# A change to a kernel

A Trainium2 kernel in raw Bass. Each change is traced through the code before it is run; then its result is given, and at the end why.

## The inputs

From the reference program:

~~~python
kernel_name = 'mk_xattn_seq_d1_seqx_r2_59d396'
~~~

The reference program's inputs, by name, type and shape:

~~~text
x: float32 [16, 100, 640]
ctx_768: float32 [16, 722, 384]
L0_xattn_Wq: float32 [640, 640]
L0_xattn_Wk: float32 [384, 640]
L0_xattn_Wv: float32 [384, 640]
L0_xattn_Wq_ca: float32 [4, 640]
L0_xattn_Wk_ca: float32 [384, 640]
L0_xattn_Wv_ca: float32 [384, 640]
L0_xattn_Wout: float32 [640, 640]
L0_xattn_b_out: float32 [640]
~~~

## The kernel

This version passes the check below. Parts that the changes do not touch are left out, as marked.

~~~python
from contextlib import ExitStack
import concourse.bass as bass
from concourse import mybir
F32 = mybir.dt.float32
F32R = mybir.dt.float32r
ALU = mybir.AluOpType
ACT = mybir.ActivationFunctionType
AX = mybir.AxisListType
B, S, H = 16, 100, 640
HEADS = 8
D = H // HEADS
C = 384
T = 4
KEYS = 722 - T
NT = B * S
R = HEADS * S
HT = HEADS * T
ST = 3 * HT
SCALE = float(D) ** -0.5
CT = C // 128
FT = H // 128
KT = 6
KP = (KEYS + KT - 1) // KT
KPAD = KT * KP
HALF = KPAD // 2
RH = R // 2
GT = 4 * S
STK = 3 * D // 2
EX = STK - D
SLOTS = 4
def pieces(f):
    found = []
    for h in range(HEADS):
        lo, hi = max(128 * f, D * h), min(128 * (f + 1), D * (h + 1))
        if lo < hi:
            found.append((h, lo - D * h, lo - 128 * f, hi - lo))
# ... lines 37 to 45 left out
def raw(ap):
    return ap.bitcast(F32)
# ... lines 48 to 50 left out
def products(a, b):
    return ((a[0], b[0]), (a[0], b[1]), (a[1], b[0]))
def build(nc, x, xT, encT, encN, caT, asel, Wq, WqT, Wk, Wv, WqcaBD, Wkca, Wvca, Wout, bout, out):
    q_d = nc.dram_tensor("q_split", [2, H, NT], F32R).ap()
    g_d = nc.dram_tensor("g_split", [2, HT, NT], F32R).ap()
    v2_d = nc.dram_tensor("v2_split", [2, B, T, H], F32R).ap()
    m_d = nc.dram_tensor("m_split", [2, B, D, HEADS, HT], F32R).ap()
    hs_d = nc.dram_tensor("hs_all", [H, NT], F32).ap()
    with ExitStack() as keep:
        Wv_s = [keep.enter_context(nc.sbuf_tensor(f"Wv_{p}", [128, CT, H], F32R)) for p in "hl"]
        ident = keep.enter_context(nc.sbuf_tensor("ident", [128, 128], F32))
        headmask = keep.enter_context(nc.sbuf_tensor("headmask", [ST, HEADS], F32))
        wk_keep = keep.enter_context(nc.sbuf_tensor("Wk_keep", [128, 2 * CT * H], F32R))
        eT_keep = keep.enter_context(nc.sbuf_tensor("encT_keep", [128, 2 * CT * KEYS], F32R))
        Wk_s = [wk_keep[:, p * CT * H:(p + 1) * CT * H].rearrange("p (c n) -> p c n", c=CT) for p in range(2)]
        Wo_s = [t[:, 0:FT * H].rearrange("p (c n) -> p c n", c=FT) for t in (wk_keep, eT_keep)]
        eT_s = [eT_keep[:, p * CT * KEYS:(p + 1) * CT * KEYS].rearrange("p (c k) -> p c k", c=CT) for p in range(2)]
        prepare(nc, Wk_s, Wv_s, eT_s, ident, headmask, xT, encT, caT, Wq, WqT, Wk, Wv, WqcaBD, Wkca, Wvca,
                q_d, g_d, v2_d, m_d)
        attend(nc, Wk_s, Wv_s, Wo_s, eT_s, ident, headmask, x, encT, encN, asel, Wout, q_d, g_d, v2_d, m_d, hs_d)
        project_out(nc, Wo_s, x, bout, hs_d, out)
def prepare(nc, Wk_s, Wv_s, eT_s, ident, headmask, xT, encT, caT, Wq, WqT, Wk, Wv, WqcaBD, Wkca, Wvca,
            q_d, g_d, v2_d, m_d):
    with ExitStack() as ctx:
        def sb(name, shape, dt=F32):
            return ctx.enter_context(nc.sbuf_tensor(name, shape, dt))
        def pair(name, shape):
            return [sb(f"{name}_{p}", shape, F32R) for p in "hl"]
        def sem(name):
            return ctx.enter_context(nc.semaphore(name))
# ... lines 81 to 83 left out
        wq, wg = pair("wq", [128, FT, H]), pair("wg", [128, FT, HT])
        ca_s, wkca, wvca = pair("caT", [128, CT, B * T]), pair("Wkca", [128, CT, H]), pair("Wvca", [128, CT, H])
# ... lines 86 to 88 left out
        items = {
# ... lines 90 to 96 left out
            "Wv": (tiled(Wv), [w[:, :, :] for w in Wv_s]),
# ... lines 98 to 100 left out
        done = {n: k + 1 for k, n in enumerate(order)}
        raws = [sb(f"raw{j}", [128, CT * KEYS]) for j in range(RING)]
        xraw, xs = sb("xT_raw", [128, FT, GT]), pair("xT", [128, FT, GT])
        qs, gs = pair("q", [128, FT, GT]), pair("g", [HT, GT])
        hraw = [sb(f"WqT_raw{j}", [D, H]) for j in range(2)]
        wqT = [pair(f"WqT{j}", [D, H]) for j in range(2)]
        M = [pair(f"M{j}", [D, B, HEADS, T]) for j in range(2)]
        k2T, v2 = pair("k2T", [D, HEADS, B * T]), pair("v2", [B * T, H])
        credit = sb("credit", [1, 1])
        ps = [ctx.enter_context(nc.psum_tensor(f"psq{j}", [128, 512], F32)) for j in range(NP)]
        psw = [ctx.enter_context(nc.psum_tensor(f"psw{j}", [128, 512], F32)) for j in range(2)]
# ... lines 112 to 127 left out
        with nc.Block() as block:
            @block.sync
            def _(sp):
# ... lines 131 to 137 left out
                def load_head(h, j):
                    sp.dma_start(hraw[j][:, :], WqT[bass.ds(h * D, D), :]).then_inc(s_hraw[j], 16)
                def store_q(g):
                    wait_apart(sp, s_qlo, NP * g + NP, s_pass)
                    for p in range(2):
                        sp.dma_start(raw(tiled(q_d[p])[:, :, bass.ds(g * GT, GT)]),
                                     raw(qs[p][:, :, :])).then_inc(s_qst, 16)
                        sp.dma_start(raw(g_d[p][:, bass.ds(g * GT, GT)]), raw(gs[p][:, :])).then_inc(s_qst, 16)
                def store_m(h, j):
                    wait_apart(sp, s_mlo, h + 1, s_pass)
                    for p in range(2):
                        dst = m_d[p][:, :, bass.ds(h, 1), :].rearrange("b d o n -> d b (o n)")
                        sp.dma_start(raw(dst), raw(M[j][p][:, :, :, :].rearrange("d b a t -> d b (a t)")))\
# ... lines 151 to 165 left out
                for p in range(2):
                    sp.dma_start(raw(v2_d[p].rearrange("b t n -> (b t) n")), raw(v2[p][:, :])).then_inc(s_v2st, 16)
# ... lines 168 to 187 left out
            def _(pool):
# ... lines 189 to 195 left out
                for k in range(3):
                    block = headmask[k * HT:(k + 1) * HT, :]
                    for op in (dict(base=0, pattern=[[-T, HEADS]], channel_multiplier=1),
                               dict(base=T - 1, pattern=[[T, HEADS]], channel_multiplier=-1)):
# ... lines 200 to 205 left out
            def ps_m(j):
                return psw[j][0:D, :].rearrange("d (a b t) -> d a b t", a=HEADS, b=B)
            def output(j, p):
                return qs[p][:, j, :] if j < FT else gs[p][:, :]
            def ps_output(j):
                return ps[j][0:(128 if j < FT else HT), 0:GT]
            @block.scalar
            def _(act):
                def high(n):
                    k = order.index(n)
                    act.wait_ge(s_raw[k % RING], 16 * (k // RING + 1))
                    nc.scalar.activation(items[n][1][0], rawview(n), ACT.Copy).then_inc(s_hi, 1)
                def x_high(g, cs=range(FT), first=False):
# ... lines 219 to 221 left out
                    for c in cs:
                        nc.scalar.activation(xs[0][:, c, :], xraw[:, c, :], ACT.Copy).then_inc(s_xhi, 1)
                def q_high(g, first=False):
                    if not first:
                        act.wait_ge(s_qst, 16 * STORES * g)
                    for j in range(NP):
                        act.wait_ge(s_q, NP * g + j + 1)
                        nc.scalar.activation(output(j, 0), ps_output(j), ACT.Copy, scale=SCALE).then_inc(s_qhi, 1)
                def head_high(h, g, j, first=False):
# ... lines 231 to 233 left out
                    nc.scalar.activation(wqT[j][0][:, :], hraw[j][:, :], ACT.Copy).then_inc(s_hhi, 1)
                def m_high(h, g, j):
                    act.wait_ge(s_m, h + 1)
                    act.wait_ge(s_mst, 1 + 64 * (g - 1))
                    nc.scalar.activation(m_view(j, 0), ps_m(j), ACT.Copy).then_inc(s_mhi, 1)
                high("Wq0")
                x_high(0, range(0, 3), first=True)
                high("Wq1")
                x_high(0, range(3, FT), first=True)
                for n in ("Wg", "caT", "Wkca", "Wvca"):
                    high(n)
# ... lines 245 to 247 left out
                nc.scalar.activation(k2T[0][:, :, :], psw[0][0:D, :].rearrange("d (h n) -> d h n", h=HEADS),
                                     ACT.Copy, scale=SCALE).then_inc(s_k2hi, 1)
                for j in range(2):
                    act.wait_ge(s_v2, j + 1)
                    nc.scalar.activation(v2[0][:, j * 320:(j + 1) * 320], psw[1 - j][0:B * T, 0:320],
                                         ACT.Copy).then_inc(s_v2hi, 1)
                high("Wk")
                high("Wv")
                head_high(0, 0, 0, first=True)
                head_high(1, 0, 1, first=True)
                def group(g, last=False):
                    q_high(g)
                    if last:
                        high("enc")
# ... lines 262 to 272 left out
            def _(dve):
# ... lines 274 to 303 left out
                nc.vector.scalar_tensor_tensor(out=k2T[1][:, :, :].rearrange("d h n -> d (h n)"), in0=psw[0][0:D, :],
                                               scalar=SCALE, in1=k2T[0][:, :, :].rearrange("d h n -> d (h n)"),
                                               op0=ALU.mult, op1=ALU.subtract).then_inc(s_k2lo, 1)
                for j in range(2):
                    cols = slice(j * 320, (j + 1) * 320)
                    dve.wait_ge(s_v2hi, j + 1)
                    nc.vector.tensor_tensor(v2[1][:, cols], psw[1 - j][0:B * T, 0:320], v2[0][:, cols],
# ... lines 311 to 330 left out
            def _(pe):
                def queries(g, first=False):
                    for j in range(NP):
# ... lines 334 to 338 left out
                        for c in range(FT):
# ... lines 340 to 344 left out
                            for a, b in products(w, xs):
                                mm = pe.matmul(ps_output(j), a, b[:, c, :], start=(n == 0), stop=(n == 3 * FT - 1))
                                n += 1
                        mm.then_inc(s_q, 1)
                def m_head(h, j, first=False):
# ... lines 350 to 354 left out
                    for h1 in range(HEADS):
                        for n, (w, k) in enumerate(products(wqT[j], k2T)):
                            mm = pe.matmul(psw[j][0:D, h1 * B * T:(h1 + 1) * B * T], w[:, h1 * D:(h1 + 1) * D],
                                           k[:, bass.ds(h, 1), :].rearrange("d o n -> d (o n)"),
                                           start=(n == 0), stop=(n == 2))
                    mm.then_inc(s_m, 1)
                queries(0, first=True)
                pe.wait_ge(s_lo, done["Wkca"])
                for h in range(HEADS):
                    n = 0
                    for c in range(CT):
                        for w, a in products(wkca, ca_s):
                            mm = pe.matmul(psw[0][0:D, h * B * T:(h + 1) * B * T], w[:, c, h * D:(h + 1) * D],
                                           a[:, c, :], start=(n == 0), stop=(n == 3 * CT - 1))
                            n += 1
                mm.then_inc(s_k2, 1)
                pe.wait_ge(s_lo, done["Wvca"])
                for j in range(2):
# ... lines 373 to 375 left out
                    for c in range(CT):
                        for a, w in products(ca_s, wvca):
                            mm = pe.matmul(psw[1 - j][0:B * T, 0:320], a[:, c, :], w[:, c, j * 320:(j + 1) * 320],
                                           start=(n == 0), stop=(n == 3 * CT - 1))
                            n += 1
                    mm.then_inc(s_v2, 1)
# ... lines 382 to 390 left out
def attend(nc, Wk_s, Wv_s, Wo_s, eT_s, ident, headmask, x, encT, encN, asel, Wout, q_d, g_d, v2_d, m_d, hs_d):
    with ExitStack() as ctx:
        def sb(name, shape, dt=F32):
            return ctx.enter_context(nc.sbuf_tensor(name, shape, dt))
        def pair(name, shape):
            return [sb(f"{name}_{p}", shape, F32R) for p in "hl"]
        def sem(name):
            return ctx.enter_context(nc.semaphore(name))
        PRING = 3
        PARTS = CT
        KQ = KT // PARTS
        encT_raw, enc_raw = sb("encT_raw", [128, CT * KEYS]), sb("enc_raw", [128, KT * C])
        rawT = encT_raw[:, :].rearrange("p (c k) -> p c k", c=CT)
        rawN = enc_raw[0:KP, :].rearrange("p (k c) -> p k c", k=KT)
        eT = eT_s
        eN = pair("encN", [KP, KT, C])
        kT = [pair(f"kT{j}", [128, KEYS]) for j in range(2)]
# ... lines 408 to 414 stand in the diff
        xr, xs = sb("x_raw", [S, H]), pair("x", [S, H])
        ar, As = sb("a_raw", [ST, S]), sb("a", [ST, S], F32R)
# ... lines 417 to 423 stand in the diff
        P2x3 = sb("P2x3", [S, 3, HEADS, T])
        P2T = sb("P2T", [ST, S], F32R)
        st1 = sb("st1", [S, 3, HEADS])
        st2 = sb("st2", [S, 3, HEADS])
        hs1T = [[PT[p][0:D, 0:4, (7 - half) * S:(8 - half) * S] for half in range(2)] for p in range(2)]
# ... lines 429 to 435 stand in the diff
            c2max c2sub c2sum c2inv c2norm p2lo ready wohi wolo passed_sp passed_pool
            encThi encT encNhi encN gbd ahi a xhi xlo v2bd""".split()
        s = {n: sem("s_" + n) for n in names}
        s_lift = [sem(f"s_lift{f}") for f in range(FT)]
        score_slot = [0, 1, 1, 0, 0, 1, 0, 0]
        k_slot = [1, 1, 0, 0, 1]
        def tile_in(h):
            return psS[score_slot[h]][0:S, :, 0:HALF]
        def without_overlap(t, n):
            whole = t[0:n, :, :]
            w = KEYS // 2
            step = list(list(d) for d in whole.ap)
            return bass.AP(whole.tensor, whole.offset, [step[0], [512 + HALF - w, 2], [1, w]])
        def wo_part(k):
            return slice(0, 3) if k == 0 else slice(3, FT)
# ... lines 451 to 456 stand in the diff
            @block.sync
            def _(sp):
                def free(name, n, first):
                    if not first:
                        wait_apart(sp, s[name], n, s["passed_sp"])
                def load_q(b, first=False):
                    free("scores", HEADS * b, first)
                    for p in range(2):
                        q3 = q_d[p].rearrange("(h d) n -> d h n", d=D)[:, :, bass.ds(b * S, S)]
                        sp.dma_start(raw(qst[p][0:D, :, :]), raw(q3)).then_inc(s["qin"], 16)
                        qh = q_d[0].rearrange("(h d) n -> d h n", d=D)[p * EX:(p + 1) * EX, :, bass.ds(b * S, S)]
                        sp.dma_start(raw(qst[p][D:STK, :, :]), raw(qh)).then_inc(s["qin"], 16)
                def load_encT(b, first=False):
                    free("encT", PARTS * (b - 1), first)
                    sp.dma_start(rawT[:, :, :], encT[bass.ds(b, 1)].rearrange("o (c p) k -> p (o c) k", p=128))\
                      .then_inc(s["rawT"], 16)
                def load_ga(b, first=False):
                    free("gbd", b, first)
                    for k, p in enumerate((0, 1, 0)):
                        sp.dma_start(raw(g[k * HT:(k + 1) * HT, :]), raw(g_d[p][:, bass.ds(b * S, S)]))\
                          .then_inc(s["gin"], 16)
                    free("a", b, first)
                    sp.dma_start(ar[:, :], asel[bass.ds(b, 1)].rearrange("o p j -> (o p) j")).then_inc(s["ain"], 16)
                def load_x(b, first=False):
                    free("xlo", b, first)
                    sp.dma_start(xr[:, :], x[bass.ds(b, 1)].rearrange("o p j -> (o p) j")).then_inc(s["xin"], 16)
# ... lines 483 to 489 stand in the diff
                    sp.dma_start(rawN[:, :, :], encN[bass.ds(b, 1)].rearrange("o (k p) c -> p (o k) c", p=KP))\
                      .then_inc(s["rawN"], 16)
                def lift(b, f, heads=range(HEADS), first=False):
                    wait_apart(sp, s["klo"], FT * b + f + 1, s["passed_sp"])
                    for h, r0, a0, n in pieces(f):
                        if h not in heads:
                            continue
                        if h >= SLOTS or not first:
                            wait_apart(sp, s["scores"], HEADS * b + h + 1 - SLOTS, s["passed_sp"])
                        j = h % SLOTS
                        high = kT[f % 2][0][a0:a0 + n, :].rearrange("p (o k) -> p o k", o=1)
                        sp.dma_start(raw(kst[r0:r0 + n, :, j, :]), raw(high.to_broadcast([n, 2, KEYS])))\
                          .then_inc(s_lift[f], 16)
                        for p, r, m in low_pieces(r0, n):
                            sp.dma_start(raw(kst[D + r - EX * p:D + r - EX * p + m, p, j, :]),
                                         raw(kT[f % 2][1][a0 + r - r0:a0 + r - r0 + m, :])).then_inc(s_lift[f], 16)
                def load_v2(b):
                    for k, p in enumerate((0, 0, 1)):
                        src = v2_d[p][bass.ds(b, 1)].to_broadcast([HEADS, T, H])
                        sp.dma_start(raw(v2[k * HT:(k + 1) * HT, :]), raw(src)).then_inc(s["v2in"], 16)
                def store_hs(b, half):
                    wait_apart(sp, s["hs"], 2 * b + half + 2, s["passed_sp"])
                    dst = hs_d.rearrange("(a h d) n -> a d h n", a=2, d=D)[half][:, :, bass.ds(b * S, S)]
                    sp.dma_start(dst, hs[:, :].rearrange("d (h n) -> d h n", h=4)).then_inc(s["hsout"], 16)
# ... lines 514 to 520 left out
                def batch(i, first=False, last=False):
# ... lines 522 to 531 left out
                    if not first:
                        wait_apart(sp, s["hsp"], 2 * i, s["passed_sp"])
# ... lines 534 to 553 left out
                sp.wait_ge(s["hsout"], 1 + 16 * 2 * B)
            @block.gpsimd
            def _(pool):
                def spread_g(b, first=False):
                    pool.wait_ge(s["gin"], 48 * b + 48)
                    if not first:
                        pool.wait_ge(s["b2s"], 2 * b)
                    nc.gpsimd.tensor_tensor(
                        gbd[:, :, :], g[:, :].rearrange("p (o j) -> p o j", o=1).to_broadcast([ST, HEADS, S]),
                        headmask[:, :].rearrange("p (h o) -> p h o", o=1).to_broadcast([ST, HEADS, S]),
                        ALU.mult).then_inc(s["gbd"], 1)
                    pool.wait_ge(s["gbd"], b + 1)
                    wait_apart(pool, s["ain"], 16 * b + 16, s["passed_pool"])
                    nc.gpsimd.tensor_copy(As[:, :], ar[:, :]).then_inc(s["ahi"], 1)
                    pool.wait_ge(s["ahi"], b + 1)
                    low = slice(2 * HT, ST)
                    nc.gpsimd.tensor_tensor(As[low, :], ar[low, :], As[low, :], ALU.subtract).then_inc(s["a"], 1)
                    pool.wait_ge(s["a"], b + 1)
                def split_x(b, first=False):
                    wait_apart(pool, s["xin"], 16 * b + 16, s["passed_pool"])
# ... lines 574 to 579 left out
                def encT_low(b):
                    for c in range(PARTS):
                        pool.wait_ge(s["encThi"], PARTS * (b - 1) + c + 1)
                        nc.gpsimd.tensor_tensor(eT[1][:, c, :], rawT[:, c, :], eT[0][:, c, :],
                                                ALU.subtract).then_inc(s["encT"], 1)
                        pool.wait_ge(s["encT"], PARTS * (b - 1) + c + 1)
                def enc_low(b):
                    for c in range(PARTS):
                        ks = slice(c * KQ, (c + 1) * KQ)
                        pool.wait_ge(s["encNhi"], PARTS * b + c + 1)
                        nc.gpsimd.tensor_tensor(eN[1][:, ks, :], rawN[:, ks, :], eN[0][:, ks, :],
                                                ALU.subtract).then_inc(s["encN"], 1)
                        pool.wait_ge(s["encN"], PARTS * b + c + 1)
                def spread_v2(b):
                    pool.wait_ge(s["v2in"], 48 * b + 48)
                    v = v2[:, :].rearrange("p (h d) -> p h d", h=HEADS)
                    nc.gpsimd.tensor_tensor(
                        v, v, headmask[:, :].rearrange("p (h o) -> p h o", o=1).to_broadcast([ST, HEADS, D]),
# ... lines 598 to 610 left out
            def _(pe):
                def scores(i, h):
                    if h == 0:
                        pe.wait_ge(s["qin"], 64 * i + 64)
# ... lines 615 to 625 left out
                    for half in range(2):
                        k0 = half * (KEYS - HALF)
                        for p in range(2):
                            mm = pe.matmul(psS[score_slot[h]][0:S, half, 0:HALF], qst[p][:, h, :],
                                           kst[:, p, h % SLOTS, k0:k0 + HALF], start=(p == 0), stop=(p == 1))
                    mm.then_inc(s["scores"], 1)
                def keys(b, f, first=False):
# ... lines 633 to 644 left out
                    for half in range(2):
                        k0 = half * (KEYS - HALF)
                        j = 0
                        for c in range(CT):
                            for w, e in products(Wk_s, eT):
                                mm = pe.matmul(psS[k_slot[f]][:, half, 0:HALF], w[:, c, f * 128:(f + 1) * 128],
                                               e[:, c, k0:k0 + HALF], start=(j == 0), stop=(j == 3 * CT - 1))
                                j += 1
                    mm.then_inc(s["kp"], 1)
                def turn(i, h, first=False):
# ... lines 655 to 657 left out
                    if h in (0, 4) and not first:
                        pe.wait_ge(s["hs"], 2 * i + (h == 4))
                    for k in range(KT):
                        mm = pe.transpose(psT[0:KP, k // 3, (k % 3) * S:(k % 3 + 1) * S],
                                          P[h % PRING][:, k * KP:(k + 1) * KP], ident[0:S, 0:S])
                    mm.then_inc(s["pt"], 1)
                def context(i, u, first=False):
                    half, c = divmod(u, CT)
# ... lines 666 to 668 left out
                    if u == CT:
                        pe.wait_ge(s["ptlo"], HEADS * i + HEADS)
                    if u or not first:
                        pe.wait_ge(s["ulo"], 2 * CT * i + u)
                    j = 0
                    for k in range(KT):
                        for e, a in products(eN, PT):
                            mm = pe.matmul(psB[:, 1, 0:RH], e[:, k, c * 128:(c + 1) * 128],
                                           a[:, k, half * RH:(half + 1) * RH], start=(j == 0), stop=(j == 3 * KT - 1))
                            j += 1
                    mm.then_inc(s["u"], 1)
                def values(i, half, last=False):
                    pe.wait_ge(s["ulo"], 2 * CT * i + CT * (half + 1))
                    if half == 0:
                        pe.wait_ge(s["ptlo"], HEADS * i + HEADS)
                    elif not last:
# ... lines 685 to 699 stand in the diff
                        pe.wait_ge(s["gbd"], i + 1)
                        pe.wait_ge(s["a"], i + 1)
                        if not first:
                            pe.wait_ge(s["p2lo"], i)
                    else:
                        pe.wait_ge(s["b2sub"], 2 * i + 1)
                    pe.matmul(psB[0:S, 0, 0:RH], As[:, :],
                              gbd[:, 4 * half:4 * half + 4, :].rearrange("p h j -> p (h j)"),
                              start=True, stop=True).then_inc(s["b2s"], 1)
                def b2_turn(i, half):
# ... lines 710 to 713 left out
                    for h in range(4):
                        mm = pe.transpose(psB[0:S, 0, h * S:(h + 1) * S], P1[:, 4 * half + h, :], ident[0:S, 0:S])
                    mm.then_inc(s["b2t"], 1)
                def b2_values(i, half):
                    if half == 0:
                        pe.wait_ge(s["p1lo"], 2 * i + 2)
                        pe.wait_ge(s["xlo"], i + 1)
                    else:
                        pe.wait_ge(s["hs1lo"], 2 * i + 1)
                    for h in range(4):
                        hh = 4 * half + h
                        for j, (w, a) in enumerate(products(xs, P1T)):
                            mm = pe.matmul(psB[0:D, 0, h * S:(h + 1) * S],
                                           w[:, hh * D:(hh + 1) * D], a[:, hh, :], start=(j == 0), stop=(j == 2))
                    mm.then_inc(s["b2pv"], 1)
# ... lines 729 to 740 stand in the diff
                                 ident[0:S, 0:S]).then_inc(s["b2t2"], 1)
                def batch(i, first=False, last=False):
                    if not first:
                        context(i - 1, 3)
                    keys(i, 3)
                    if not first:
                        values(i - 1, 0)
                    scores(i, 2)
                    b2_turn(i, 0)
# ... lines 750 to 805 left out
            def _(act):
# ... lines 807 to 815 left out
                def pt_high(i, h):
                    act.wait_ge(s["pt"], HEADS * i + h + 1)
                    nc.scalar.activation(
                        PT[0][:, :, h * S:(h + 1) * S].rearrange("p (a k) n -> p a k n", a=2),
                        psT[0:KP, :, 0:3 * S].rearrange("p a (k n) -> p a k n", k=3), ACT.Copy).then_inc(s["pthi"], 1)
                def k_high(b, f, first=False):
# ... lines 822 to 826 left out
                    nc.scalar.activation(halves(kT[f % 2][0][:, :]), without_overlap(psS[k_slot[f]], 128),
                                         ACT.Copy).then_inc(s["khi"], 1)
                def encT_high(b, c):
                    if c == 0:
                        act.wait_ge(s["rawT"], 16 * b)
                    nc.scalar.activation(eT[0][:, c, :], rawT[:, c, :], ACT.Copy).then_inc(s["encThi"], 1)
                def enc_high(b, c):
                    if c == 0:
                        act.wait_ge(s["rawN"], 16 * b + 16)
                    ks = slice(c * KQ, (c + 1) * KQ)
                    nc.scalar.activation(eN[0][:, ks, :], rawN[:, ks, :], ACT.Copy).then_inc(s["encNhi"], 1)
                def u_high(i, u):
# ... lines 839 to 849 stand in the diff
                def b2_pt_high(i, half):
                    act.wait_ge(s["b2t"], 2 * i + half + 1)
                    nc.scalar.activation(P1T[0][:, 4 * half:4 * half + 4, :].rearrange("p h j -> p (h j)"),
                                         psB[0:S, 0, 0:RH], ACT.Copy).then_inc(s["p1hi"], 1)
                def b2_hs_high(i, half):
                    act.wait_ge(s["b2pv"], 2 * i + half + 1)
                    nc.scalar.activation(hs1T[0][half], psB[0:D, 0, 0:RH].rearrange("d (h n) -> d h n", h=4), ACT.Copy).then_inc(s["hs1hi"], 1)
                def b2_exp2(i):
                    act.wait_ge(s["c2sub"], i + 1)
                    nc.scalar.activation(P2[:, :, :], P2[:, :, :], ACT.Exp).then_inc(s["b2exp2"], 1)
                def b2_pt2_high(i):
                    act.wait_ge(s["b2t2"], i + 1)
                    nc.scalar.activation(P2T[:, :], psB[0:ST, 0, 0:S], ACT.Copy).then_inc(s["p2hi"], 1)
                def wo_high(k):
                    act.wait_ge(s[f"woin{k}"], 16)
                    nc.scalar.activation(Wo_s[0][:, wo_part(k), :], wo_raw(k), ACT.Copy).then_inc(s["wohi"], 1)
                def batch(i, first=False, last=False):
# ... lines 867 to 873 stand in the diff
                    if not first:
                        u_high(i - 1, 4)
                    pt_high(i, 1)
                    expo(i, 3)
                    b2_pt_high(i, 1)
                    k_high(i, 4)
                    if not last:
                        encT_high(i + 1, 0)
                    pt_high(i, 2)
                    if not last:
                        encT_high(i + 1, 1)
                    expo(i, 4)
                    if not first:
                        u_high(i - 1, 5)
                    pt_high(i, 3)
                    if not last:
                        encT_high(i + 1, 2)
                    b2_hs_high(i, 0)
# ... lines 892 to 899 stand in the diff
                    if not last:
                        k_high(i + 1, 0)
                    b2_hs_high(i, 1)
                    pt_high(i, 5)
                    expo(i, 7)
                    u_high(i, 0)
                    b2_exp2(i)
                    if not last:
                        k_high(i + 1, 1)
# ... lines 909 to 919 left out
                nc.scalar.activation(st2[:, 2, :], ident[0:S, 0:HEADS], ACT.Copy).then_inc(s["hsout"], 1)
                for f in range(3):
                    k_high(0, f, first=True)
                expo(0, 0, first=True)
                b2_exp(0)
                expo(0, 1, first=True)
                batch(0, first=True)
                with act.Fori(1, B - 1) as i:
                    batch(i)
# ... lines 929 to 939 stand in the diff
                    dve.wait_ge(s["scores"], HEADS * i + h + 1)
                    nc.vector.tensor_reduce(negmax[:, h:h + 1], tile_in(h), AX.XY, ALU.max,
                                            negate=True).then_inc(s["negmax"], 1)
                def norm(i, h):
                    dve.wait_ge(s["exp"], HEADS * i + h + 1)
                    nc.vector.reciprocal(inv[:, h:h + 1], total[:, h:h + 1]).then_inc(s["inv"], 1)
                    dve.wait_ge(s["inv"], HEADS * i + h + 1)
                    nc.vector.tensor_scalar(P[h % PRING][:, 0:KEYS], P[h % PRING][:, 0:KEYS], inv[:, h:h + 1],
                                            None, ALU.mult).then_inc(s["norm"], 1)
                def pt_low(i, h):
                    dve.wait_ge(s["pthi"], HEADS * i + h + 1)
                    o = [PT[p][:, :, h * S:(h + 1) * S].rearrange("p (a k) n -> p a k n", a=2) for p in range(2)]
# ... lines 952 to 964 stand in the diff
                    v = psB[0:S, 0, 0:RH].rearrange("p (h j) -> p h j", h=4)
                    hh = slice(4 * half, 4 * half + 4)
                    nc.vector.tensor_reduce(st1[:, 0, hh], v, AX.X, ALU.max, negate=True).then_inc(s["b2max"], 1)
                    dve.wait_ge(s["b2max"], 2 * i + half + 1)
                    nc.vector.tensor_tensor(
                        P1[:, hh, :], v, st1[:, 0, hh].rearrange("p (h o) -> p h o", o=1).to_broadcast([S, 4, S]),
                        ALU.add).then_inc(s["b2sub"], 1)
                def b2_norm(i):
                    dve.wait_ge(s["b2exp"], i + 1)
                    nc.vector.tensor_reduce(st1[:, 1, :], P1[:, :, :], AX.X, ALU.add).then_inc(s["b2sum"], 1)
# ... lines 975 to 977 left out
                    nc.vector.tensor_tensor(
                        P1[:, :, :], P1[:, :, :],
                        st1[:, 2, :].rearrange("p (h o) -> p h o", o=1).to_broadcast([S, HEADS, S]),
                        ALU.mult).then_inc(s["b2norm"], 1)
                def b2_pt_low(i, half):
                    dve.wait_ge(s["p1hi"], 2 * i + half + 1)
                    o = [P1T[p][:, 4 * half:4 * half + 4, :].rearrange("p h j -> p (h j)") for p in range(2)]
                    nc.vector.tensor_tensor(o[1], psB[0:S, 0, 0:RH], o[0], ALU.subtract).then_inc(s["p1lo"], 1)
                def b2_hs_low(i, half):
                    dve.wait_ge(s["hs1hi"], 2 * i + half + 1)
                    nc.vector.tensor_tensor(hs1T[1][half], psB[0:D, 0, 0:RH].rearrange("d (h n) -> d h n", h=4), hs1T[0][half],
# ... lines 989 to 999 stand in the diff
                    nc.vector.tensor_reduce(st2[:, 1, :], P2[:, :, :], AX.X, ALU.add).then_inc(s["c2sum"], 1)
                    dve.wait_ge(s["c2sum"], i + 1)
                    nc.vector.reciprocal(st2[:, 2, :], st2[:, 1, :]).then_inc(s["c2inv"], 1)
                    dve.wait_ge(s["c2inv"], i + 1)
                    nc.vector.tensor_tensor(
                        P2x3[:, :, :, :], P2[:, :, :].rearrange("p (o h) t -> p o h t", o=1).to_broadcast([S, 3, HEADS, T]),
                        st2[:, 2, :].rearrange("p (o h u) -> p o h u", o=1, u=1).to_broadcast([S, 3, HEADS, T]),
                        ALU.mult).then_inc(s["c2norm"], 1)
                def b2_pt2_low(i):
                    dve.wait_ge(s["p2hi"], i + 1)
                    low = slice(HT, 2 * HT)
                    nc.vector.tensor_tensor(P2T[low, :], psB[low, 0, 0:S], P2T[low, :],
                                            ALU.subtract).then_inc(s["p2lo"], 1)
                def wo_low(k):
                    dve.wait_ge(s["wohi"], k + 1)
                    nc.vector.tensor_tensor(Wo_s[1][:, wo_part(k), :], wo_raw(k), Wo_s[0][:, wo_part(k), :],
                                            ALU.subtract).then_inc(s["wolo"], 1)
                def batch(i, first=False, last=False):
                    norm(i, 0)
                    b2_norm(i)
# ... lines 1020 to 1025 stand in the diff
                    pt_low(i, 0)
                    norm(i, 2)
                    if not first:
                        u_low(i - 1, 4)
                    pt_low(i, 1)
                    rowmax(i, 3)
                    b2_pt_low(i, 1)
                    k_low(i, 4)
                    norm(i, 3)
                    pt_low(i, 2)
                    rowmax(i, 4)
                    rowmax(i, 5)
                    if not first:
                        u_low(i - 1, 5)
# ... lines 1040 to 1045 stand in the diff
                    norm(i, 6)
                    if not last:
                        k_low(i + 1, 0)
                    b2_hs_low(i, 1)
                    pt_low(i, 5)
                    rowmax(i, 7)
                    u_low(i, 0)
                    norm(i, 7)
                    b2_less_max2(i)
# ... lines 1055 to 1070 left out
                for j in range(PRING):
                    nc.vector.memset(P[j][:, KEYS:KPAD], 0.0).then_inc(s["hs" if j == 0 else "ready"], 1)
                for f in range(3):
                    k_low(0, f)
                b2_less_max(0, 0)
                rowmax(0, 0)
                b2_less_max(0, 1)
                rowmax(0, 1)
                batch(0, first=True)
                with dve.Fori(1, B - 1) as i:
# ... lines 1081 to 1090 stand in the diff
            return ctx.enter_context(nc.sbuf_tensor(name, shape, dt))
        def sem(name):
            return ctx.enter_context(nc.semaphore(name))
        FULL, REST = divmod(NT, 128)
        HW = H // 2
        hsr = [sb(f"hsT_raw{j}", [128, FT, 128]) for j in range(2)]
        hsT = [[sb(f"hsT{j}_{p}", [128, FT, 128], F32R) for p in "hl"] for j in range(2)]
        xin = [sb(f"x_in{j}", [128, H]) for j in range(2)]
        res = [sb(f"res{j}", [128, H]) for j in range(2)]
        bias = sb("bias", [128, H])
        ps = [ctx.enter_context(nc.psum_tensor(f"pso{j}", [128, 2, 512], F32)) for j in range(2)]
# ... lines 1102 to 1105 left out
        with nc.Block() as block:
            @block.sync
            def _(sp):
# ... lines 1109 to 1114 left out
                sp.dma_start(bias[:, :], bout.rearrange("(o n) -> o n", o=1).to_broadcast([128, H])).then_inc(s_b, 16)
# ... lines 1116 to 1122 left out
            def _(act):
                def load_x(r, j, n=128):
                    act.dma_start(xin[j][0:n, :], x2[bass.ds((2 * r + j) * 128, n), :]).then_inc(s_x[j], 16)
                def high(r, j, n=128, first=False):
                    act.wait_ge(s_in[j], 16 * r + 16)
                    if not first:
                        act.wait_ge(s_mm, 2 * r + j - 1)
                    nc.scalar.activation(hsT[j][0][:, :, 0:n], hsr[j][:, :, 0:n], ACT.Copy).then_inc(s_hi, 1)
# ... lines 1131 to 1135 left out
                high(0, 0, first=True)
                high(0, 1, first=True)
                with act.Fori(0, FULL // 2 - 1) as r:
                    for j in range(2):
                        store(r, j)
                        load_x(r + 1, j)
                        high(r + 1, j)
                store(FULL // 2 - 1, 0)
                load_x(FULL // 2, 0, REST)
                high(FULL // 2, 0, REST)
# ... lines 1146 to 1150 left out
            def _(pe):
                def tile(r, j, n=128, first=False):
# ... lines 1153 to 1155 left out
                    for half in range(2):
                        k = 0
                        for c in range(FT):
                            for a, w in products(hsT[j], wo):
                                mm = pe.matmul(ps[j][0:n, half, 0:HW], a[:, c, 0:n], w[:, c, half * HW:(half + 1) * HW],
                                               start=(k == 0), stop=(k == 3 * FT - 1))
                                k += 1
                    mm.then_inc(s_mm, 1)
# ... lines 1164 to 1170 left out
            def _(dve):
# ... lines 1172 to 1175 left out
                def finish(r, j, n=128, first=False):
# ... lines 1177 to 1179 left out
                    v = [t[0:n, :].rearrange("p (a k) -> p a k", a=2) for t in (res[j], bias, xin[j])]
                    nc.vector.tensor_tensor(v[0], ps[j][0:n, :, 0:HW], v[1], ALU.add).then_inc(s_sum, 1)
                    dve.wait_ge(s_sum, 2 * r + j + 1)
                    dve.wait_ge(s_x[j], 16 * r + 16)
                    nc.vector.tensor_tensor(v[0], v[0], v[2], ALU.add).then_inc(s_res, 1)
# ... lines 1185 to 1199 left out
def kernel(x, ctx_768, L0_xattn_Wq, L0_xattn_Wk, L0_xattn_Wv, L0_xattn_Wq_ca, L0_xattn_Wk_ca, L0_xattn_Wv_ca,
# ... lines 1201 to 1213 left out
    wg = _np.zeros((H, HT), x.dtype)
    for h in range(HEADS):
        wg[h * D:(h + 1) * D, h * T:(h + 1) * T] = Wq_ca[:, h * D:(h + 1) * D].T
    laid = {
        "x": x,
        "xT": x.reshape(NT, H).T,
        "encT": enc.transpose(0, 2, 1),
        "encN": encN,
        "caT": ca.reshape(B * T, C).T,
        "asel": _np.tile(ca[:, :, picked], (1, 3 * HEADS, 1)),
        "Wq": Wq,
        "WqT": Wq.T,
# ... lines 1226 to 1243 left out
~~~

## The check

Each version is built for the chip and then run in the instruction-level simulator with its race detector on. The run must end, and the outputs must be finite and agree with the reference within bounds. A version can fail by a data race, a semaphore race, a deadlock, NaN or inf, wrong values, a read of memory that it has not written, or a refusal by the build. The simulator fills memory that was never written with NaN and refuses most reads of bytes that still belong to an earlier tile.

## Change 1, to the kernel above

~~~diff
--- before.py
+++ after.py
@@ -408,7 +408,7 @@
         kst = sb("kstack", [STK, 2, SLOTS, KEYS], F32R)
         P = [sb(f"probs{j}", [S, KPAD]) for j in range(PRING)]
         PT = pair("PT", [KP, KT, R])
-        UT = pair("UT", [128, CT, RH])
+        UT = sb("UT", [128, CT, 4, 2, S], F32R)
         qst = pair("qstack", [STK, HEADS, S])
         hs = sb("hs", [D, RH])
         negmax, total, inv = sb("negmax", [S, HEADS]), sb("total", [S, HEADS]), sb("inv", [S, HEADS])
@@ -417,7 +417,7 @@
         g = sb("g_in", [ST, S], F32R)
         gbd = sb("gbd", [ST, HEADS, S], F32R)
         v2 = sb("v2bd", [ST, H], F32R)
-        Ms = pair("Min", [D, HEADS, HEADS, T])
+        Ms = sb("Min", [D, 2, HEADS, HEADS, T], F32R)
         P1 = sb("P1", [S, HEADS, S])
         P1T = pair("P1T", [S, HEADS, S])
         P2 = sb("P2", [S, HEADS, T])
@@ -429,7 +429,7 @@
         psS = [ctx.enter_context(nc.psum_tensor(f"psS{j}", [128, 2, 512], F32)) for j in range(2)]
         psT = ctx.enter_context(nc.psum_tensor("psT", [128, 2, 512], F32))
         psB = ctx.enter_context(nc.psum_tensor("psB", [128, 2, 512], F32))
-        names = """rawT rawN qin gin ain xin v2in min hsout woin0 woin1
+        names = """c2copy c2add hs1st rawT rawN qin gin ain xin v2in min hsout woin0 woin1
             scores pt u kp hsp b2s b2t b2pv b2c b2t2
             exp pthi uhi khi b2exp p1hi hs1hi b2exp2 p2hi
             negmax inv norm ptlo ulo klo hs b2max b2sub b2sum b2inv b2norm p1lo hs1lo
@@ -451,6 +451,8 @@
         def wo_raw(k):
             n = len(range(*wo_part(k).indices(FT)))
             return (encT_raw, enc_raw)[k][:, 0:n * H].rearrange("p (c n) -> p c n", c=n)
+        def heads4(ap):
+            return ap.rearrange("p (h n) -> p h n", h=4)
         def halves(ap):
             return ap.rearrange("p (a k) -> p a k", a=2)
         with nc.Block() as block:
@@ -483,7 +485,7 @@
                 def load_m(b, first=False):
                     free("b2c", b, first)
                     for p in range(2):
-                        sp.dma_start(raw(Ms[p][:, :, :, :].rearrange("d h a t -> d h (a t)")),
+                        sp.dma_start(raw(Ms[:, p, :, :, :].rearrange("d h a t -> d h (a t)")),
                                      raw(m_d[p][bass.ds(b, 1)].rearrange("o d h n -> (o d) h n"))).then_inc(s["min"], 16)
                 def load_enc(b, first=False):
                     free("encN", PARTS * b, first)
@@ -685,15 +687,21 @@
                         pe.wait_ge(s["ptlo"], HEADS * i + HEADS + 4)
                     if half == 0:
                         pe.wait_ge(s["v2bd"], i + 1)
+                    if half == 1:
+                        pe.wait_ge(s["hs"], 2 * i + 2)
                     for h in range(4):
                         hh = slice((4 * half + h) * D, (4 * half + h + 1) * D)
-                        o = psT[0:D, half, h * S:(h + 1) * S]
-                        j = 0
+                        both = psT[0:D, h // 2, (h % 2) * 2 * S:(h % 2 + 1) * 2 * S]
+                        o = psT[0:D, h // 2, (h % 2) * 2 * S:(h % 2) * 2 * S + S]
+                        def high(c):
+                            return pe.matmul(both, Wv_s[0][:, c, hh], UT[:, c, h, :, :].rearrange("p a n -> p (a n)"),
+                                             start=(c == 0), stop=(c == CT - 1))
+                        for c in range(CT - 1):
+                            high(c)
                         for c in range(CT):
-                            for w, a in products(Wv_s, UT):
-                                pe.matmul(o, w[:, c, hh], a[:, c, h * S:(h + 1) * S], start=(j == 0), stop=False)
-                                j += 1
-                        mm = pe.matmul(o, v2[:, hh], P2T[:, :], start=False, stop=True)
+                            pe.matmul(o, Wv_s[1][:, c, hh], UT[:, c, h, 0, :], start=False, stop=False)
+                        pe.matmul(o, v2[:, hh], P2T[:, :], start=False, stop=False)
+                        mm = high(CT - 1)
                     mm.then_inc(s["hsp"], 1)
                 def b2_scores(i, half, first=False):
                     if half == 0:
@@ -729,12 +737,15 @@
                 def b2_scores2(i):
                     pe.wait_ge(s["hs1lo"], 2 * i + 2)
                     pe.wait_ge(s["min"], 32 * i + 32)
+                    a = [[t[h // 4][:, h % 4, :] for h in range(HEADS)] for t in hs1T]
+                    def high(h):
+                        return pe.matmul(psB[0:S, 0, 0:2 * HT], a[0][h], Ms[:, :, :, h, :],
+                                         start=(h == 0), stop=(h == HEADS - 1))
+                    for h in range(HEADS - 1):
+                        high(h)
                     for h in range(HEADS):
-                        for j, (a, w) in enumerate(products([t[h // 4][:, h % 4, :] for t in hs1T],
-                                                            [t[:, :, h, :] for t in Ms])):
-                            mm = pe.matmul(psB[0:S, 0, 0:HT], a, w, start=(h == 0 and j == 0),
-                                           stop=(h == HEADS - 1 and j == 2))
-                    mm.then_inc(s["b2c"], 1)
+                        pe.matmul(psB[0:S, 0, 0:HT], a[1][h], Ms[:, 0, :, h, :], start=False, stop=False)
+                    high(HEADS - 1).then_inc(s["b2c"], 1)
                 def b2_turn2(i):
                     pe.wait_ge(s["c2norm"], i + 1)
                     pe.transpose(psB[0:ST, 0, 0:S], P2x3[:, :, :, :].rearrange("p k h t -> p (k h t)"),
@@ -839,11 +850,7 @@
                     act.wait_ge(s["u"], 2 * CT * i + u + 1)
                     if u == CT:
                         act.wait_ge(s["hsp"], 2 * i + 1)
-                    nc.scalar.activation(UT[0][:, u % CT, :], psB[:, 1, 0:RH], ACT.Copy).then_inc(s["uhi"], 1)
-                def hs_out(i, half):
-                    act.wait_ge(s["hsp"], 2 * i + half + 1)
-                    act.wait_ge(s["hsout"], 32 * i + 16 * half + 1)
-                    nc.scalar.activation(hs[:, :], psT[0:D, half, 0:RH], ACT.Copy).then_inc(s["hs"], 1)
+                    nc.scalar.activation(UT[:, u % CT, :, 0, :], heads4(psB[:, 1, 0:RH]), ACT.Copy).then_inc(s["uhi"], 1)
                 def b2_exp(i):
                     act.wait_ge(s["b2sub"], 2 * i + 2)
                     nc.scalar.activation(P1[:, :, :], P1[:, :, :], ACT.Exp).then_inc(s["b2exp"], 1)
@@ -867,7 +874,6 @@
                     k_high(i, 3)
                     if not first:
                         u_high(i - 1, 3)
-                        hs_out(i - 1, 0)
                     expo(i, 2)
                     b2_pt_high(i, 0)
                     pt_high(i, 0)
@@ -892,8 +898,6 @@
                     expo(i, 5)
                     enc_high(i, 0)
                     enc_high(i, 1)
-                    if not first:
-                        hs_out(i - 1, 1)
                     enc_high(i, 2)
                     expo(i, 6)
                     pt_high(i, 4)
@@ -929,11 +933,9 @@
                 batch(B - 1, last=True)
                 wo_high(0)
                 u_high(B - 1, 3)
-                hs_out(B - 1, 0)
                 u_high(B - 1, 4)
                 u_high(B - 1, 5)
                 wo_high(1)
-                hs_out(B - 1, 1)
             @block.vector
             def _(dve):
                 def rowmax(i, h):
@@ -952,13 +954,19 @@
                     nc.vector.tensor_tensor(
                         o[1], psT[0:KP, :, 0:3 * S].rearrange("p a (k n) -> p a k n", k=3), o[0],
                         ALU.subtract).then_inc(s["ptlo"], 1)
+                def hs_out(i, half):
+                    dve.wait_ge(s["hsp"], 2 * i + half + 1)
+                    dve.wait_ge(s["hsout"], 32 * i + 16 * half + 1)
+                    v = psT[0:D, :, 0:4 * S].rearrange("d b (h a n) -> d b h a n", h=2, a=2)
+                    nc.vector.tensor_tensor(hs[:, :].rearrange("d (b h n) -> d b h n", b=2, h=2),
+                                            v[:, :, :, 0, :], v[:, :, :, 1, :], ALU.add).then_inc(s["hs"], 1)
                 def k_low(b, f):
                     dve.wait_ge(s["khi"], FT * b + f + 1)
                     nc.vector.tensor_tensor(halves(kT[f % 2][1][:, :]), without_overlap(psS[k_slot[f]], 128),
                                             halves(kT[f % 2][0][:, :]), ALU.subtract).then_inc(s["klo"], 1)
                 def u_low(i, u):
                     dve.wait_ge(s["uhi"], 2 * CT * i + u + 1)
-                    nc.vector.tensor_tensor(UT[1][:, u % CT, :], psB[:, 1, 0:RH], UT[0][:, u % CT, :],
+                    nc.vector.tensor_tensor(UT[:, u % CT, :, 1, :], heads4(psB[:, 1, 0:RH]), UT[:, u % CT, :, 0, :],
                                             ALU.subtract).then_inc(s["ulo"], 1)
                 def b2_less_max(i, half):
                     dve.wait_ge(s["b2s"], 2 * i + half + 1)
@@ -989,11 +997,18 @@
                                             ALU.subtract).then_inc(s["hs1lo"], 1)
                 def b2_less_max2(i):
                     dve.wait_ge(s["b2c"], i + 1)
-                    v = psB[0:S, 0, 0:HT].rearrange("p (h t) -> p h t", h=HEADS)
-                    nc.vector.tensor_reduce(st2[:, 0, :], v, AX.X, ALU.max, negate=True).then_inc(s["c2max"], 1)
+                    nc.vector.tensor_copy(P2[:, :, :], psB[0:S, 0, HT:2 * HT].rearrange("p (h t) -> p h t", h=HEADS))\
+                      .then_inc(s["c2copy"], 1)
+                    dve.wait_ge(s["c2copy"], i + 1)
+                    nc.vector.tensor_tensor(P2[:, :, :], psB[0:S, 0, 0:HT].rearrange("p (h t) -> p h t", h=HEADS),
+                                            P2[:, :, :], ALU.add).then_inc(s["c2add"], 1)
+                    dve.wait_ge(s["c2add"], i + 1)
+                    nc.vector.tensor_reduce(st2[:, 0, :], P2[:, :, :], AX.X, ALU.max, negate=True)\
+                      .then_inc(s["c2max"], 1)
                     dve.wait_ge(s["c2max"], i + 1)
                     nc.vector.tensor_tensor(
-                        P2[:, :, :], v, st2[:, 0, :].rearrange("p (h o) -> p h o", o=1).to_broadcast([S, HEADS, T]),
+                        P2[:, :, :], P2[:, :, :],
+                        st2[:, 0, :].rearrange("p (h o) -> p h o", o=1).to_broadcast([S, HEADS, T]),
                         ALU.add).then_inc(s["c2sub"], 1)
                 def b2_norm2(i):
                     dve.wait_ge(s["b2exp2"], i + 1)
@@ -1020,6 +1035,7 @@
                     norm(i, 1)
                     k_low(i, 3)
                     if not first:
+                        hs_out(i - 1, 0)
                         u_low(i - 1, 3)
                     rowmax(i, 2)
                     b2_pt_low(i, 0)
@@ -1040,6 +1056,8 @@
                     pt_low(i, 3)
                     b2_hs_low(i, 0)
                     norm(i, 4)
+                    if not first:
+                        hs_out(i - 1, 1)
                     norm(i, 5)
                     rowmax(i, 6)
                     pt_low(i, 4)
@@ -1081,10 +1099,12 @@
                     batch(i)
                 batch(B - 1, last=True)
                 wo_low(0)
+                hs_out(B - 1, 0)
                 u_low(B - 1, 3)
                 u_low(B - 1, 4)
                 u_low(B - 1, 5)
                 wo_low(1)
+                hs_out(B - 1, 1)
 def project_out(nc, wo, x, bout, hs_d, out):
     with ExitStack() as ctx:
         def sb(name, shape, dt=F32):
~~~

### Trace

1. The hunks in order.
 - UT changes from a pair `[128, CT, RH]` to one tile `[128, CT, 4, 2, S]`.
 - Ms changes from a pair to `[D, 2, HEADS, HEADS, T]`.
 - Names gain `c2copy`, `c2add`, `hs1st`.
 - `heads4` is new, and `load_m` writes `Ms[:, p, ...]`.
 - `values` lays the heads over both psT banks, 200 columns each, and waits on `hs` for half 1.
 - `b2_scores2` writes 64 columns of psB bank 0.
 - `u_high` and `u_low` write planes 0 and 1 of UT.
 - `hs_out` leaves ScalarE for VectorE and adds two column sets of psT.
 - `b2_less_max2` gains a copy and an add through P2.
 - The call sites of `hs_out` move.

2. Sizes. The old UT pair held 2·3·400 = 2400 fp32 per partition, and the new tile holds 3·4·2·100 = 2400. The old Ms pair held 2·256 = 512, and the new tile holds 512. There is no space growth.

3. UT writers and readers. `UT[:, u % CT, :, 0, :]` is [128, 4, 100] and `heads4(psB[:, 1, 0:RH])` is [128, 4, 100]. `u_low` fills plane 1 after `uhi`. `values` waits `ulo` at 2·CT·i + CT·(half+1), so for i=0 it waits for 3 and then 6, and all six slabs of both planes are written before the read. The moving view "p a n -> p (a n)" is 200 contiguous elements.

4. Does the new accumulation in `values` keep its sums? For head h the bank is h//2 and the columns start at 200·(h%2). `high(0)` starts, `high(1)` adds, then three Wv-low matmuls and the v2 matmul add into the first 100 columns, and `high(2)` stops. The first 100 columns hold hi·hi + lo·hi + v2, and the next 100 hold hi·lo. Head 1 starts in the same bank after head 0 has finished. The Trainium skill's PSUM page says that a start clears bits and not data, so head 0 survives. The true result needs both column sets added.

5. Does half 1 overwrite half 0 before it is evacuated? Both halves now use both banks. `hs` receives 1 from the `P[0]` memset, and `hs_out(i, 0)` raises it to 2i+2. The added `pe.wait_ge(s["hs"], 2 * i + 2)` therefore passes only after that evacuation: 2 for i=0, 16 for i=7, 32 for i=15. `turn(i, 0)` waits for 2i, which `hs_out(i-1, 0)` supplies, and `turn(i, 4)` waits for 2i+1, which `hs_out(i-1, 1)` supplies. The bank reuse is ordered.

6. The removed ScalarE `hs_out` carried the wait `hsp >= 2i` ahead of `u_high(i, 0)`, which overwrites UT slab 0 after `values(i-1, 1)` has read it. Is that order lost? ScalarE still runs `pt_high(i, 5)` first, which waits `pt` at 8i+6. That requires `turn(i, 5)`, behind `turn(i, 4)` on the PE, and `turn(i, 4)` waited for `hs` 2i+1, itself after `hsp` 2i. The chain remains. For half 1, `u_high` keeps its own `hsp` wait of 2i+1 at u == CT.

7. Deadlock through the new VectorE position. `hs_out(i-1, 0)` stands after `k_low(i, 3)`, and the PE order is `context(i-1, 3)`, `keys(i, 3)`, `values(i-1, 0)`. The printed waits of `values` need `u_low(i-1, 2)` and `pt_low(i-1, 7)`, which come earlier by their counts. `hs_out(i-1, 1)` stands after `norm(i, 4)`. `values(i-1, 1)` needs `u_low(i-1, 5)`, `pt_low(i, 3)` and `hs_out(i-1, 0)`, all earlier on VectorE. Part of the PE batch order is left out; no cycle shows in the printed lines. `hsout` starts at 1 from ScalarE, so `hs_out(0, 0)` waiting for 1 can pass.

8. `b2_scores2`. `Ms[:, :, :, h, :]` is [80, 2, 8, 4], 64 elements, matching `psB[0:S, 0, 0:2 * HT]`. Columns 0–31 receive hi·hi and lo·hi, and columns 32–63 hi·lo. `start` is only on h=0 and `stop` on h=7. `load_m` fills plane p for p = 0 and 1, and `min` at 32i+32 covers both loads.

9. `b2_less_max2`. The copy takes columns 32–63 into P2, and `c2copy` at i+1 is awaited. The add then has one PSUM input, psB, and one SBUF input, P2. `c2add` is awaited before the reduction, and `c2max` before the subtraction. The old readers of P2 ended with `c2norm`, which `b2_turn2` and `p2hi` carry back to VectorE through `b2_pt2_low`. psB is next rewritten by `b2_turn2` after `c2norm`. This place closes.

10. Operand legality of the new `hs_out`. The view is `v = psT[0:D, :, 0:4 * S]`, rearranged to [80, 2, 2, 2, 100]. The instruction is `nc.vector.tensor_tensor(hs..., v[:, :, :, 0, :], v[:, :, :, 1, :], ALU.add)`. Shapes agree: [80, 2, 2, 100] for the output and both inputs. psT is a `psum_tensor`, so in0 and in1 are both PSUM tensors. Does either pass through SBUF first, as in step 9? No copy precedes it, and `hs1st`, declared in this diff, is neither incremented nor awaited by any printed line.

11. The rule. The Trainium skill's PSUM page states that a VectorE instruction may take at most one tensor input from PSUM, and that the chip reads the second as zeros without an error. Neither exemption applies: neither input is a pointer scalar, and this is not a match-value pair. The violation is in a line traced for every batch, so it exists at build time whatever the schedule. If a builder let it through, the hi·lo part would vanish on the chip and hs would be hi·hi + lo·hi + v2, finite and slightly off. Which of the two happens depends on an operand check that no printed line shows.

12. Weighing. Orders, counts, layouts and space close in steps 2 to 9. The one fault is the two-PSUM-input add in `hs_out`, certain on every schedule. An operand combination that the hardware does not allow is expected to be met first at the build; wrong values is the second possibility. The forecast is a refusal by the build.

Verdict before the run: the build refuses it (chance of passing: 10 in 100).

### Result

The version was refused by the build.

~~~text
AssertionError: tensor_tensor: in0 and in1 cannot both be in PSUM; an instruction reads at most one non-scalar input from PSUM (copy one to SBUF first)
  line 939, in attend: @block.vector
  line 1099, in _: batch(i)
  line 1038, in batch: hs_out(i - 1, 0)
  line 961, in hs_out: nc.vector.tensor_tensor(hs[:, :].rearrange("d (b h n) -> d b h n", b=2, h=2),
~~~

## Trying a fix

Steps 10 and 11 found this fault. The message's in0 and in1 are the column sets `v[:, :, :, 0, :]` and `v[:, :, :, 1, :]` of psT in `hs_out`; line 961 is that add, and line 1038 its call in `batch`.

~~~diff
--- before.py
+++ after.py
@@ -959,6 +959,8 @@
                     dve.wait_ge(s["hsout"], 32 * i + 16 * half + 1)
                     v = psT[0:D, :, 0:4 * S].rearrange("d b (h a n) -> d b h a n", h=2, a=2)
-                    nc.vector.tensor_tensor(hs[:, :].rearrange("d (b h n) -> d b h n", b=2, h=2),
-                                            v[:, :, :, 0, :], v[:, :, :, 1, :], ALU.add).then_inc(s["hs"], 1)
+                    o = hs[:, :].rearrange("d (b h n) -> d b h n", b=2, h=2)
+                    nc.vector.tensor_copy(o, v[:, :, :, 1, :]).then_inc(s["hs1st"], 1)
+                    dve.wait_ge(s["hs1st"], 2 * i + half + 1)
+                    nc.vector.tensor_tensor(o, v[:, :, :, 0, :], o, ALU.add).then_inc(s["hs"], 1)
                 def k_low(b, f):
                     dve.wait_ge(s["khi"], FT * b + f + 1)
~~~

The add now reads one PSUM input and `hs`. The copy stands behind the `hsout` wait, so the previous store has read `hs`. `hs1st` rises once per half, so its count is 2i + half + 1, and `hs` still rises only after both psT reads. No space is added. The remaining risk is a fault that the refusal hid, chiefly a cycle through the left-out PE order; the printed waits show none. Chance of passing: 85 in 100.

The patched version passed the check.

The pass confirms that one PSUM input per instruction cures the fault for the check, and that the orders around `hs` hold in the simulator; the patched version was not run on a chip. Both column sets are still added, and the `hs1st` wait orders only the copy before the add that needs it. VectorE gives up the single-instruction evacuation. ScalarE, where `hs_out` stood before, could make the copy instead.

## Why change 1 failed

The deciding rule is in the Trainium skill's PSUM page: one VectorE instruction may take at most one tensor input from PSUM. The assertion enforces it at build time.

Before the change, all products of a head went into the same 100 columns of psT. The old `hs_out` on ScalarE was then a plain copy with one input, so no second PSUM operand arose.

On a chip. The build refuses this version, so no program exists and nothing reaches a chip.

The trace in hindsight. Steps 10 and 11 decided it: both inputs are views of psT, and the skill's rule allows one.

Step 7 rested partly on left-out PE order, as it says. Step 11 left open whether the builder checks operands; the message settles that it does. The refused version never ran, so its orderings in steps 5 to 7 were untested. The patched version keeps the layouts, the `values` wait on `hs` and the places of the `hs_out` calls, and its run met no deadlock or race.

To carry over. When a change gives a VectorE instruction two tensor inputs, check which memory each lives in; pointer scalars and the match-value pairs aside, at most one may be in PSUM. If both are, copy one to SBUF first or rearrange the work so that only one PSUM input is left.
